# A change to a kernel

A Trainium2 kernel in raw Bass. Each change is traced through the code before it is run; then its result is given, and at the end why.

## The inputs

The reference program's inputs, by name, type and shape:

~~~text
x: float32 [8, 128, 16, 16]
L0_conv_Wq: float32 [128, 128]
L0_conv_bq: float32 [128]
L0_conv_Wk: float32 [128, 128]
L0_conv_bk: float32 [128]
L0_conv_Wv: float32 [128, 128]
L0_conv_bv: float32 [128]
L1_conv_w_in: float32 [256, 128]
L1_conv_b_in: float32 [256]
L1_conv_dw_w: float32 [224, 1, 7, 7]
L1_conv_dw_b: float32 [224]
L1_conv_pw0_w: float32 [64, 32]
L1_conv_pw0_b: float32 [64]
L1_conv_pw1_w: float32 [128, 64]
L1_conv_pw1_b: float32 [128]
L1_conv_w_out: float32 [128, 128]
L1_conv_b_out: float32 [128]
~~~

## The kernel

This version passes the check below.

~~~python
from contextlib import ExitStack
import concourse.bass as bass
from concourse import mybir
F32 = mybir.dt.float32
ALU = mybir.AluOpType
ACT = mybir.ActivationFunctionType
AX_X = mybir.AxisListType.X
C = 128
B, H, W = 8, 16, 16
HW = H * W
NTOK = B * HW
S = 4
GN = 4
K = 7
PAD = K // 2
GC = C // H
PITCH = W + PAD
ROW = 160
BW = B * W
CH = 512
NCH = NTOK // CH
IPC = CH // HW
QUAD = 4
EPS = 1e-5
POOL_CHUNKS = (0, 1)
POOL_RESIDUAL = (2, 3)
ACT_IMAGES = (3, 5, 7)
WARM = (6, 3, 6, 8, 3, 3, 6)
POOL_QUADS = (1, 2)
ACT_QUADS = (3, 4, 5)
COUT = 16
PW0_AFTER = 8
ROWS = IPC * H + (IPC - 1) * PAD
STACK = PAD + (ROWS + 2 * PAD) * PITCH
OFF_BLOCK = -1e30
DIMS = (C // 4, C // 2, C)
DVE_CH = 32
DVE_AT = DIMS[2] - DVE_CH
ACCS = 2
PARTS = ((0, 0, 4, 0, 32), (1, 0, 4, 0, 64), (1, 32, 4, 1, 0), (2, 0, DVE_AT // GC, 1, 32))
GROUPS = [(part, j) for part in PARTS for j in range(part[2])]
G0 = [[part[0] for part, _ in GROUPS].index(s) for s in range(3)]
NGR = [[part[0] for part, _ in GROUPS].count(s) for s in range(3)]
NG = sum(NGR)
NQ = NG // QUAD
EARLY = [("wq", C), ("wk", C), ("wv", C), ("ident", C), ("offmask", C), ("blk", GC),
         ("bq", 1), ("bk", 1), ("bv", 1), ("b_inA", 1), ("b_inB", 1), ("pw0_b", 1), ("pw1_b", 1),
         ("b_out", 1), ("eps", 1), ("dw_b", NG)]
LATE = [("dve_taps", K * K), ("dve_bias", 1), ("w_in", 2 * C), ("pw0", DIMS[1]), ("pw1", C), ("w_out", C)]
def columns(layout):
    at, out = 0, {}
    for name, n in layout:
        out[name] = (at, at + n)
        at += n
    return out, at
E_COL, E_N = columns(EARLY)
L_COL, L_N = columns(LATE)
def build(nc, x, gavg, early, late, taps, out):
    with ExitStack() as ctx:
        def sb(name, shape):
            return ctx.enter_context(nc.sbuf_tensor(name, shape, F32))
        def sem(name):
            return ctx.enter_context(nc.semaphore(name))
        x_sb = sb("x_sb", [C, B, H, W])
        x1 = sb("x1", [C, B, H, W])
        x1n = sb("x1n", [C, B, HW])
        g_sb = sb("g_sb", [C, C])
        e_sb = sb("e_sb", [C, E_N])
        l_sb = sb("l_sb", [C, L_N])
        taps_sb = sb("taps_sb", [C, NG, K, H])
        toep = sb("toep", [C, NG, K, GC, H])
        abcA = sb("abcA", [C, H, ROW])
        abcB = sb("abcB", [C, H, ROW])
        cin = sb("cin", [C, NG, ROW])
        cout = x1n[:, :, :].rearrange("p b n -> p (b n)").rearrange("p (g n) -> p g n", n=BW)
        dw = [sb("dw0", [C, H, BW]),
              x_sb[:, :, :, :].rearrange("p b h w -> p (b h w)").rearrange("p (h n) -> p h n", h=H),
              sb("dw2", [C, H, BW])]
        abcU = sb("abcU", [C, NCH, STACK])
        stack = sb("stack", [C, STACK])
        acc = sb("acc", [C, ACCS, ROWS, W])
        p0 = abcA[:, :, :].rearrange("p h r -> p (h r)")[0:DIMS[1], 0:NTOK].rearrange("p (k h n) -> p k h n", k=NCH, h=H)
        dwU = abcU[:, :, :].rearrange("p k n -> p (k n)")[:, 0:NCH * ROWS * W].rearrange(
            "p (k n) -> p k n", k=NCH)
        staged = sb("staged", [C, 2 * IPC, H, W])
        room = [[t[:, :, :].rearrange("p h n -> p (h n)"), 0] for t in (dw[0], dw[2])]
        def tmp(*shape):
            n = 1
            for d in shape:
                n *= d
            r = next(r for r in room if r[1] + n <= NTOK)
            at, r[1] = r[1], r[1] + n
            names = "abc"[:len(shape)]
            dims = {m: d for m, d in zip(names, shape)}
            return r[0][:, at:at + n].rearrange(f"p ({' '.join(names)}) -> p {' '.join(names)}", **dims)
        st = sb("st", [C, B, 6])
        colsum = tmp(B, H, S)
        sums = tmp(2, B, H)
        pairs = tmp(len(POOL_CHUNKS) * IPC, HW // 2)
        dev = sb("dev", [C, B, 2])
        dev2 = sb("dev2", [C, B, 2])
        vpart = sb("vpart", [C, B, 2])
        std = sb("std", [C, B])
        warm = sb("warm", [C, 3])
        a1 = sb("a1", [C, B])
        b1 = sb("b1", [C, B])
        scaled = tmp(2, B, H)
        normed = tmp(2, B, H)
        q_sb = tmp(C)
        k_sb = tmp(C)
        v_sb = tmp(C)
        score = tmp(C)
        nmax = sb("nmax", [C, 1])
        probs = tmp(C)
        rsum = sb("rsum", [C, 1])
        rinv = sb("rinv", [C, 1])
        pnorm = tmp(C)
        pT = tmp(C)
        o_sb = tmp(B, H)
        mdiff = sb("mdiff", [C, B])
        msum = sb("msum", [C, B])
        m2 = sb("m2", [C, B])
        rcen = tmp(B, H)
        rsq = sb("rsq", [C, B])
        within = sb("within", [C, B])
        vbias = sb("vbias", [C, 1])
        xrow = tmp(B, H)
        yrow = tmp(B, H)
        ysum = sb("ysum", [C, B])
        yd = tmp(B, H)
        yd2 = tmp(B, H)
        yq = sb("yq", [C, B])
        v2 = sb("v2", [C, B])
        std2 = sb("std2", [C, B])
        a2 = sb("a2", [C, B])
        b2 = sb("b2", [C, B])
        bank = [ctx.enter_context(nc.psum_tensor(f"bank{i}", [C, CH], F32)) for i in range(8)]
        conv_bank = [bank[4], bank[5], bank[6]]
        psM, psV = bank[6], bank[7]
        psQ, psK, psVt, psS = bank[0], bank[1], bank[2], bank[3]
        psP, psO = bank[4], bank[0]
        unread = bank[5]
        def ecol(name, rows=C):
            a, b = E_COL[name]
            return e_sb[0:rows, a:b]
        def lcol(name, rows=C):
            a, b = L_COL[name]
            return l_sb[0:rows, a:b]
        x_in = [sem(f"x_in{i}") for i in range(NCH)]
        gavg_in, early_in, late_in = sem("gavg_in"), sem("early_in"), sem("late_in")
        taps_in = [sem(f"taps_in{i}") for i in range(3)]
        pairs_done, colsum_pool = sem("pairs_done"), sem("colsum_pool")
        stats_done, mean_ps, vpart_done, var_ps = sem("stats_done"), sem("mean_ps"), sem("vpart_done"), sem("var_ps")
        std_done, std2_done = sem("std_done"), sem("std2_done")
        normed_done, qk_ps, v_ps, q_done, k_done, v_done = (
            sem("normed_done"), sem("qk_ps"), sem("v_ps"), sem("q_done"), sem("k_done"), sem("v_done"))
        score_ps, score_done, exp_done, pnorm_done = sem("score_ps"), sem("score_done"), sem("exp_done"), sem("pnorm_done")
        pT_ps, pT_done, o_ps = sem("pT_ps"), sem("pT_done"), sem("o_ps")
        ysum_done, mean2_ps, v2_done, var2_ps = sem("ysum_done"), sem("mean2_ps"), sem("v2_done"), sem("var2_ps")
        affine_done, vbias_done = sem("affine_done"), sem("vbias_done")
        x1n_dve, x1n_act = sem("x1n_dve"), sem("x1n_act")
        inA_ps, inB_ps, inA_done, inB_done = sem("inA_ps"), sem("inB_ps"), sem("inA_done"), sem("inB_done")
        toep_dve, toep_pool, toep_act = sem("toep_dve"), sem("toep_pool"), sem("toep_act")
        inU_done, stack_in, tap_step, stack_done, stack_back, moved = (
            sem("inU_done"), sem("stack_in"), sem("tap_step"), sem("stack_done"), sem("stack_back"), sem("moved"))
        p0_done = sem("p0_done")
        o_done, x1_pool, x1_biased, staged_done = sem("o_done"), sem("x1_pool"), sem("x1_biased"), sem("staged_done")
        cin_in = [sem(f"cin_in{g}") for g in range(NG)]
        conv_ps, conv_done = sem("conv_ps"), sem("conv_done")
        dw_in = [sem(f"dw_in{i}") for i in range(3)]
        h0_done, pw0_ps, h1_done, pw1_ps, h2_done, out_ps = (
            sem("h0_done"), sem("pw0_ps"), sem("h1_done"), sem("pw1_ps"), sem("h2_done"), sem("out_ps"))
        y_done = [sem("y_pool"), sem("y_dve")]
        stored = sem("stored")
        dve_step = sem("dve_step")
        pads_done, padsU_done = sem("pads_done"), sem("padsU_done")
        x1n_need = []
        for k in range(NCH):
            upto = range((k + 1) * IPC)
            x1n_need.append((len([b for b in upto if b not in ACT_IMAGES]), len([b for b in upto if b in ACT_IMAGES])))
        def inner(t):
            return t[:, :, PAD:PAD + B * PITCH].rearrange("p h (b s) -> p b h s", s=PITCH)[:, :, :, 0:W]
        def pair(t, k):
            return t[:, :, k * IPC * W:(k + 1) * IPC * W]
        def channels(tile, first, g):
            (_, _, n, _, _), j = GROUPS[g]
            return tile[first + j:first + j + n * (GC - 1) + 1:n, :, :]
        def send_back(queue, g):
            stage, first = GROUPS[g][0][0:2]
            queue.dma_start(channels(dw[stage], first, g), cout[:, g % COUT, :]).then_inc(dw_in[stage], 16)
        def cout_free(eng, g):
            if g >= COUT:
                s = GROUPS[g - COUT][0][0]
                eng.wait_ge(dw_in[s], 16 * NGR[s])
        def toep_ready(q):
            if q in POOL_QUADS:
                return toep_pool, POOL_QUADS.index(q) + 1
            if q in ACT_QUADS:
                return toep_act, ACT_QUADS.index(q) + 1
            return toep_dve, len([i for i in range(q + 1) if i not in POOL_QUADS + ACT_QUADS])
        block = ctx.enter_context(nc.Block())
        @block.sync
        def _(sp):
            for k in range(NCH):
                sp.dma_start(x_sb[:, k * IPC:(k + 1) * IPC, :, :].rearrange("c b h w -> c b (h w)"),
                             x[k * IPC:(k + 1) * IPC].rearrange("b c h w -> c b (h w)")).then_inc(x_in[k], 16)
            sp.dma_start(e_sb[:, :], early).then_inc(early_in, 16)
            for s in range(3):
                sp.dma_start(taps_sb[:, G0[s]:G0[s] + NGR[s]], taps[:, G0[s]:G0[s] + NGR[s]]).then_inc(taps_in[s], 16)
            sp.dma_start(l_sb[:, :], late).then_inc(late_in, 16)
            sp.wait_ge(pads_done, 1)
            for g in range(NG):
                tile, first = GROUPS[g][0][3:5]
                sp.wait_ge((inA_done, inB_done)[tile], NCH)
                sp.dma_start(cin[:, g, :], channels((abcA, abcB)[tile], first, g)).then_inc(cin_in[g], 16)
            sp.wait_ge(stack_done, 1)
            sp.dma_start(dwU[DVE_AT:C], acc[:, 0, :, :].rearrange("p h w -> p (h w)")).then_inc(stack_back, 16)
            for k in range(NCH):
                sp.wait_ge(y_done[k // 2], k % 2 + 1)
                sp.dma_start(out[k * IPC:(k + 1) * IPC].rearrange("b c h w -> c b (h w)"),
                             x1[:, k * IPC:(k + 1) * IPC, :, :].rearrange("c b h w -> c b (h w)")
                             ).then_inc(stored, 16)
            sp.wait_ge(stored, 16 * NCH)
        @block.gpsimd
        def _(pool):
            for k in POOL_CHUNKS:
                im = slice(k * IPC, (k + 1) * IPC)
                pool.wait_ge(x_in[k], 16)
                xs = x_sb[:, im].rearrange("p b h w -> p (b h w)").rearrange("p (n s) -> p n s", s=2)
                nc.gpsimd.tensor_tensor(pairs[:, im], xs[:, :, 0], xs[:, :, 1], ALU.add).then_inc(pairs_done, 1)
                pool.wait_ge(pairs_done, k + 1)
                ps = pairs[:, im].rearrange("p b n -> p (b n)").rearrange("p (n s) -> p n s", s=2)
                nc.gpsimd.tensor_tensor(colsum[:, im].rearrange("p b h v -> p (b h v)"), ps[:, :, 0], ps[:, :, 1],
                                        ALU.add).then_inc(colsum_pool, 1)
            nc.gpsimd.memset(abcA[:, :, :], 0.0)
            nc.gpsimd.memset(abcB[:, :, :], 0.0).then_inc(pads_done, 1)
            pool.wait_ge(early_in, 16)
            def matrices(q, blocks=range(GC)):
                for c in blocks:
                    ins = nc.gpsimd.tensor_scalar(
                        toep[:, q * QUAD:(q + 1) * QUAD, :, c, :], taps_sb[:, q * QUAD:(q + 1) * QUAD],
                        ecol("blk")[:, c:c + 1], 1.0, ALU.mult, ALU.mult)
                    if c == GC - 1:
                        ins.then_inc(toep_pool, 1)
            for q in POOL_QUADS[0:2]:
                if (q + 1) * QUAD > G0[1]:
                    pool.wait_ge(taps_in[1], 16)
                if q != POOL_QUADS[1]:
                    matrices(q)
                    continue
                matrices(q, range(0, 2))
                pool.wait_ge(o_done, 1)
                for k in POOL_RESIDUAL:
                    im = slice(k * IPC, (k + 1) * IPC)
                    nc.gpsimd.tensor_tensor(
                        x1[:, im].rearrange("p b h w -> p (b h) w"), x_sb[:, im].rearrange("p b h w -> p (b h) w"),
                        o_sb[:, im].rearrange("p b h -> p (b h)").unsqueeze(2).to_broadcast([C, IPC * H, W]),
                        ALU.add).then_inc(x1_pool, 1)
                nc.gpsimd.memset(abcU[:, :, :], 0.0).then_inc(padsU_done, 1)
                matrices(q, range(2, GC))
            pool.wait_ge(inU_done, NCH)
            pool.dma_start(stack[:, :], abcU[DVE_AT:C, :, :]).then_inc(stack_in, 16)
            pool.wait_ge(x1n_dve, B - len(ACT_IMAGES))
            pool.wait_ge(x1n_act, len(ACT_IMAGES))
            pool.wait_ge(x1_pool, len(POOL_RESIDUAL))
            for k in range(NCH):
                im = slice(k * IPC, (k + 1) * IPC)
                nc.gpsimd.tensor_scalar(x1[:, im], x1[:, im], ecol("b_out"), 1.0, ALU.add, ALU.mult
                                        ).then_inc(x1_biased, 1)
            for g in range(G0[2]):
                pool.wait_ge(conv_done, g + 1)
                send_back(pool, g)
                if g == G0[1] - 1:
                    pool.wait_ge(dw_in[0], 16 * NGR[0])
                    pool.wait_ge(inA_done, NCH)
                    for k in range(NCH):
                        at = pair(dw[0][0:DIMS[0]], k).rearrange("p h (b w) -> p b h w", w=W)
                        nc.gpsimd.tensor_tensor(at, inner(abcA)[0:DIMS[0], k * IPC:(k + 1) * IPC], at, ALU.mult
                                                ).then_inc(h0_done, 1)
            pool.wait_ge(dw_in[1], 16 * NGR[1])
            for k in range(NCH):
                pool.wait_ge(p0_done, k + 1)
                at = pair(dw[1][0:DIMS[1]], k)
                nc.gpsimd.tensor_tensor(at, p0[:, k], at, ALU.mult).then_inc(h1_done, 1)
            pool.wait_ge(x1_biased, NCH)
            for k in range(2):
                im = slice(k * IPC, (k + 1) * IPC)
                pool.wait_ge(staged_done, k + 1)
                nc.gpsimd.tensor_tensor(x1[:, im], x1[:, im], staged[:, im], ALU.add).then_inc(y_done[0], 1)
        @block.scalar
        def _(act):
            act.dma_start(g_sb[:, :], gavg).then_inc(gavg_in, 16)
            act.wait_ge(gavg_in, 16)
            nc.scalar.activation(warm[:, 0:1], g_sb[:, 0:1], ACT.Sqrt)
            act.wait_ge(early_in, 16)
            act.wait_ge(var_ps, 1)
            nc.scalar.activation(std[:, :], psV[:, 0:B], ACT.Sqrt, bias=ecol("eps")).then_inc(std_done, 1)
            nc.scalar.activation(warm[:, 1:2], g_sb[:, 0:1], ACT.Exp)
            act.wait_ge(qk_ps, 1)
            nc.scalar.activation(q_sb[:, :], psQ[:, 0:C], ACT.Identity, bias=ecol("bq")).then_inc(q_done, 1)
            act.wait_ge(qk_ps, 2)
            nc.scalar.activation(k_sb[:, :], psK[:, 0:C], ACT.Identity, bias=ecol("bk")).then_inc(k_done, 1)
            act.wait_ge(v_ps, 1)
            nc.scalar.copy(v_sb[:, :], psVt[:, 0:C]).then_inc(v_done, 1)
            act.wait_ge(score_done, 1)
            nc.scalar.activation(probs[:, :], score[:, :], ACT.Exp, bias=nmax[:, :], accum_out=rsum[:, :]
                                 ).then_inc(exp_done, 1)
            nc.scalar.activation(warm[:, 2:3], g_sb[:, 0:1], ACT.Sqrt)
            act.wait_ge(taps_in[2], 16)
            def matrices(q, c):
                ins = nc.scalar.activation(toep[:, q * QUAD:(q + 1) * QUAD, :, c, :],
                                           taps_sb[:, q * QUAD:(q + 1) * QUAD], ACT.Copy,
                                           scale=ecol("blk")[:, c:c + 1])
                if c == GC - 1:
                    ins.then_inc(toep_act, 1)
            for c in range(GC):
                matrices(ACT_QUADS[0], c)
            act.wait_ge(var2_ps, 1)
            nc.scalar.activation(std2[:, :], psV[:, 0:B], ACT.Sqrt, bias=ecol("eps"), scale=8.0 / (GN * HW)
                                 ).then_inc(std2_done, 1)
            act.wait_ge(affine_done, 1)
            for b in ACT_IMAGES:
                if b // IPC in POOL_RESIDUAL:
                    act.wait_ge(x1_pool, len(POOL_RESIDUAL))
                nc.scalar.activation(x1n[:, b, :], x1[:, b, :, :].rearrange("p h w -> p (h w)"), ACT.Identity,
                                     bias=b2[:, b:b + 1], scale=a2[:, b:b + 1]).then_inc(x1n_act, 1)
            act.wait_ge(pads_done, 1)
            for k in range(NCH):
                act.wait_ge(inA_ps, k + 1)
                nc.scalar.activation(inner(abcA)[0:DVE_AT, k * IPC:(k + 1) * IPC],
                                     bank[k][0:DVE_AT, :].rearrange("p (b h w) -> p b h w", b=IPC, h=H),
                                     ACT.Identity, bias=ecol("b_inA", DVE_AT)).then_inc(inA_done, 1)
            for k in range(NCH):
                act.wait_ge(inB_ps, k + 1)
                nc.scalar.activation(inner(abcB)[:, k * IPC:(k + 1) * IPC],
                                     bank[4 + k][:, :].rearrange("p (b h w) -> p b h w", b=IPC, h=H),
                                     ACT.Identity, bias=ecol("b_inB")).then_inc(inB_done, 1)
            act.wait_ge(inB_ps, NCH)
            for g in range(NG):
                cout_free(act, g)
                act.wait_ge(conv_ps, g + 1)
                nc.scalar.activation(cout[:, g % COUT, :], conv_bank[g % 3][:, 0:BW], ACT.Identity,
                                     bias=ecol("dw_b")[:, g:g + 1]).then_inc(conv_done, 1)
                if g >= G0[2]:
                    act.wait_ge(conv_done, g + 1)
                    send_back(act, g)
                if g < 2 * GC:
                    matrices(ACT_QUADS[1 + g // GC], g % GC)
                k = g - PW0_AFTER - 2
                if 0 <= k < NCH:
                    act.wait_ge(pw0_ps, k + 1)
                    nc.scalar.activation(p0[:, k], bank[k][0:DIMS[1], :].rearrange("p (h n) -> p h n", h=H),
                                         ACT.Identity, bias=ecol("pw0_b", DIMS[1])).then_inc(p0_done, 1)
            for k in range(2):
                act.wait_ge(out_ps, k + 1)
                nc.scalar.copy(staged[:, k * IPC:(k + 1) * IPC],
                               bank[4 + k][:, :].rearrange("p (h b w) -> p b h w", h=H, b=IPC)
                               ).then_inc(staged_done, 1)
        @block.vector
        def _(dve):
            steps = [0]
            def link(ins):
                steps[0] += 1
                ins.then_inc(dve_step, 1)
                dve.wait_ge(dve_step, steps[0])
            def matrices(q, blocks=range(GC)):
                s = max(i for i in range(3) if G0[i] <= q * QUAD)
                dve.wait_ge(taps_in[s], 16)
                for c in blocks:
                    ins = nc.vector.tensor_scalar(
                        toep[:, q * QUAD:(q + 1) * QUAD, :, c, :], taps_sb[:, q * QUAD:(q + 1) * QUAD],
                        ecol("blk")[:, c:c + 1], None, ALU.mult)
                    if c == GC - 1:
                        ins.then_inc(toep_dve, 1)
            for k in range(NCH):
                dve.wait_ge(x_in[k], 16)
                for b in range(k * IPC, (k + 1) * IPC):
                    nc.vector.bn_stats(st[:, b, :], x_sb[:, b, :, :].rearrange("p h w -> p (h w)")
                                       ).then_inc(stats_done, 1)
            def column_sums(k):
                im = slice(k * IPC, (k + 1) * IPC)
                return nc.vector.tensor_reduce(
                    colsum[:, im], x_sb[:, im].rearrange("p b h (v s) -> p b h v s", s=S), AX_X, ALU.add)
            column_sums(2)
            dve.wait_ge(stats_done, B)
            dve.wait_ge(mean_ps, 1)
            link(nc.vector.tensor_tensor(dev[:, :, :], st[:, :, 1:6:3],
                                         psM[:, 0:B].unsqueeze(2).to_broadcast([C, B, 2]), ALU.subtract))
            link(nc.vector.tensor_tensor(dev2[:, :, :], dev[:, :, :], dev[:, :, :], ALU.mult))
            nc.vector.scalar_tensor_tensor(vpart[:, :, :], st[:, :, 2:6:3], 2.0 / HW, dev2[:, :, :],
                                           ALU.mult, ALU.add).then_inc(vpart_done, 1)
            link(column_sums(3))
            dve.wait_ge(colsum_pool, len(POOL_CHUNKS))
            link(nc.vector.tensor_reduce(
                sums[:, 0, :, :], colsum[:, :, :, :].rearrange("p b (u s) v -> p (b u) v s", s=S), AX_X, ALU.add))
            dve.wait_ge(std_done, 1)
            link(nc.vector.reciprocal(a1[:, :], std[:, :]))
            nc.vector.scalar_tensor_tensor(b1[:, :], psM[:, 0:B], -1.0, a1[:, :], ALU.mult, ALU.mult)
            def normalise(half):
                link(nc.vector.tensor_tensor(scaled[:, half, :, :], sums[:, half, :, :],
                                             a1[:, :].unsqueeze(2).to_broadcast([C, B, H]), ALU.mult))
                nc.vector.scalar_tensor_tensor(normed[:, half, :, :], scaled[:, half, :, :], 1.0 / H,
                                               b1[:, :].unsqueeze(2).to_broadcast([C, B, H]),
                                               ALU.mult, ALU.add).then_inc(normed_done, 1)
            normalise(0)
            link(nc.vector.tensor_reduce(sums[:, 1, :, :], colsum[:, :, :, :], AX_X, ALU.add))
            normalise(1)
            dve.wait_ge(early_in, 16)
            link(nc.vector.tensor_tensor(mdiff[:, :], st[:, :, 1], st[:, :, 4], ALU.subtract))
            nc.vector.tensor_tensor(msum[:, :], st[:, :, 1], st[:, :, 4], ALU.add)
            nc.vector.tensor_tensor(m2[:, :], st[:, :, 2], st[:, :, 5], ALU.add)
            nc.vector.tensor_scalar(vbias[:, :], ecol("bv"), float(W), None, ALU.mult).then_inc(vbias_done, 1)
            link(nc.vector.tensor_tensor(mdiff[:, :], mdiff[:, :], mdiff[:, :], ALU.mult))
            link(nc.vector.scalar_tensor_tensor(rcen[:, :, :], msum[:, :].unsqueeze(2).to_broadcast([C, B, H]),
                                                -W / 2.0, sums[:, 1, :, :], ALU.mult, ALU.add))
            dve.wait_ge(score_ps, 1)
            link(nc.vector.scalar_tensor_tensor(score[:, :], psS[:, 0:C], float(C) ** -0.5, ecol("offmask"),
                                                ALU.mult, ALU.add))
            nc.vector.tensor_reduce(nmax[:, :], score[:, :], AX_X, ALU.max, negate=True).then_inc(score_done, 1)
            link(nc.vector.scalar_tensor_tensor(m2[:, :], mdiff[:, :], HW / 4.0, m2[:, :], ALU.mult, ALU.add))
            link(nc.vector.tensor_tensor(rcen[:, :, :], rcen[:, :, :], rcen[:, :, :], ALU.mult))
            link(nc.vector.tensor_reduce(rsq[:, :], rcen[:, :, :], AX_X, ALU.add))
            link(nc.vector.scalar_tensor_tensor(within[:, :], rsq[:, :], -1.0 / W, m2[:, :], ALU.mult, ALU.add))
            nc.vector.tensor_scalar(within[:, :], within[:, :], 0.0, None, ALU.max)
            dve.wait_ge(vbias_done, 1)
            nc.vector.tensor_scalar(xrow[:, :, :], sums[:, 1, :, :], 1.0 / W, vbias[:, :], ALU.mult, ALU.add)
            dve.wait_ge(exp_done, 1)
            link(nc.vector.reciprocal(rinv[:, :], rsum[:, :]))
            nc.vector.tensor_scalar(pnorm[:, :], probs[:, :], rinv[:, :], None, ALU.mult).then_inc(pnorm_done, 1)
            dve.wait_ge(pT_ps, 1)
            nc.vector.tensor_copy(pT[:, :], psP[:, 0:C]).then_inc(pT_done, 1)
            dve.wait_ge(o_ps, 1)
            link(nc.vector.scalar_tensor_tensor(yrow[:, :, :].rearrange("p b h -> p (b h)"), psO[:, 0:C], float(W),
                                                xrow[:, :, :].rearrange("p b h -> p (b h)"), ALU.mult, ALU.add))
            nc.vector.tensor_reduce(ysum[:, :], yrow[:, :, :], AX_X, ALU.add).then_inc(ysum_done, 1)
            nc.vector.tensor_scalar(o_sb[:, :, :].rearrange("p b h -> p (b h)"), psO[:, 0:C], ecol("bv"),
                                    float(W), ALU.add, ALU.mult).then_inc(o_done, 1)
            dve.wait_ge(o_done, 1)
            def residual(k):
                im = slice(k * IPC, (k + 1) * IPC)
                return nc.vector.tensor_tensor(
                    x1[:, im].rearrange("p b h w -> p (b h) w"), x_sb[:, im].rearrange("p b h w -> p (b h) w"),
                    o_sb[:, im].rearrange("p b h -> p (b h)").unsqueeze(2).to_broadcast([C, IPC * H, W]), ALU.add)
            residual(0)
            dve.wait_ge(mean2_ps, 1)
            link(nc.vector.scalar_tensor_tensor(yd[:, :, :], psM[:, 0:B].unsqueeze(2).to_broadcast([C, B, H]),
                                                -8.0 / (GN * H), yrow[:, :, :], ALU.mult, ALU.add))
            link(nc.vector.tensor_tensor(yd2[:, :, :], yd[:, :, :], yd[:, :, :], ALU.mult))
            link(nc.vector.tensor_reduce(yq[:, :], yd2[:, :, :], AX_X, ALU.add))
            nc.vector.scalar_tensor_tensor(v2[:, :], yq[:, :], float(W), within[:, :], ALU.mult, ALU.add
                                           ).then_inc(v2_done, 1)
            link(residual(1))
            dve.wait_ge(std2_done, 1)
            link(nc.vector.reciprocal(a2[:, :], std2[:, :]))
            ins = nc.vector.scalar_tensor_tensor(b2[:, :], psM[:, 0:B], -8.0 / (GN * H), a2[:, :],
                                                 ALU.mult, ALU.mult)
            ins.then_inc(affine_done, 1)
            dve.wait_ge(affine_done, 1)
            for b in range(B):
                if b == POOL_RESIDUAL[0] * IPC:
                    dve.wait_ge(x1_pool, len(POOL_RESIDUAL))
                if b not in ACT_IMAGES:
                    nc.vector.tensor_scalar(x1n[:, b, :], x1[:, b, :, :].rearrange("p h w -> p (h w)"),
                                            a2[:, b:b + 1], b2[:, b:b + 1], ALU.mult, ALU.add
                                            ).then_inc(x1n_dve, 1)
            dve.wait_ge(padsU_done, 1)
            for k in range(NCH):
                dve.wait_ge(inA_ps, k + 1)
                at = abcU[DVE_AT:C, k, PAD + PAD * PITCH:PAD + PAD * PITCH + W]
                at = bass.AP(at.tensor, at.offset, [at.ap[0], [(H + PAD) * PITCH, IPC], [PITCH, H], [1, W]])
                nc.vector.tensor_scalar(at, bank[k][DVE_AT:C, :].rearrange("p (b h w) -> p b h w", b=IPC, h=H),
                                        ecol("b_inA")[DVE_AT:C], None, ALU.add).then_inc(inU_done, 1)
                if k in (0, 2):
                    matrices(0, range(k // 2, k // 2 + 1))
            matrices(0, range(2, GC))
            dve.wait_ge(late_in, 16)
            dve.wait_ge(stack_in, 16)
            for n in range(K * K):
                at = stack[:, n // K * PITCH + n % K:n // K * PITCH + n % K + 1]
                src = bass.AP(at.tensor, at.offset, [at.ap[0], [PITCH, ROWS], [1, W]])
                dst = acc[:, n % ACCS, :, :]
                tap = lcol("dve_taps")[:, n:n + 1]
                if n == 0:
                    ins = nc.vector.tensor_scalar(dst, src, tap, lcol("dve_bias"), ALU.mult, ALU.add)
                elif n < ACCS:
                    ins = nc.vector.tensor_scalar(dst, src, tap, None, ALU.mult)
                else:
                    if (n - ACCS) % (ACCS - 1) == 0:
                        dve.wait_ge(tap_step, n - 1)
                    ins = nc.vector.scalar_tensor_tensor(dst, src, tap, dst, ALU.mult, ALU.add)
                ins.then_inc(tap_step, 1)
            dve.wait_ge(tap_step, K * K)
            for n in range(1, ACCS):
                ins = nc.vector.tensor_tensor(acc[:, 0, :, :], acc[:, 0, :, :], acc[:, n, :, :], ALU.add)
                if n < ACCS - 1:
                    link(ins)
            ins.then_inc(stack_done, 1)
            dve.wait_ge(stack_back, 16)
            for k in range(NCH):
                at = dwU[DVE_AT:C, k, 0:W]
                nc.vector.tensor_copy(
                    pair(dw[2][DVE_AT:C], k).rearrange("p h (b w) -> p b h w", w=W),
                    bass.AP(at.tensor, at.offset, [at.ap[0], [(H + PAD) * W, IPC], [W, H], [1, W]])
                    ).then_inc(moved, 1)
            dve.wait_ge(dw_in[2], 16 * NGR[2])
            dve.wait_ge(moved, NCH)
            for k in range(NCH):
                dve.wait_ge(pw1_ps, k + 1)
                nc.vector.scalar_tensor_tensor(
                    pair(dw[2], k), bank[k][:, :].rearrange("p (h n) -> p h n", h=H), ecol("pw1_b"),
                    pair(dw[2], k), ALU.add, ALU.mult).then_inc(h2_done, 1)
            dve.wait_ge(x1_biased, NCH)
            for k in range(2, NCH):
                im = slice(k * IPC, (k + 1) * IPC)
                dve.wait_ge(out_ps, k + 1)
                nc.vector.tensor_tensor(x1[:, im], x1[:, im],
                                        bank[4 + k][:, :].rearrange("p (h b w) -> p b h w", h=H, b=IPC), ALU.add
                                        ).then_inc(y_done[1], 1)
        @block.tensor
        def _(pe):
            mm = nc.tensor.matmul
            gavg = g_sb[:, :]
            def keep_warm(n):
                for _ in range(n):
                    mm(unread[:, 0:C], gavg, gavg, start=True, stop=True)
            pe.wait_ge(gavg_in, 16)
            keep_warm(WARM[0])
            pe.wait_ge(stats_done, B)
            mm(psM[:, 0:B], gavg, st[:, :, 1], start=True, stop=False)
            mm(psM[:, 0:B], gavg, st[:, :, 4], start=False, stop=True).then_inc(mean_ps, 1)
            keep_warm(WARM[1])
            pe.wait_ge(vpart_done, 1)
            mm(psV[:, 0:B], gavg, vpart[:, :, 0], start=True, stop=False)
            mm(psV[:, 0:B], gavg, vpart[:, :, 1], start=False, stop=True).then_inc(var_ps, 1)
            keep_warm(WARM[2])
            pe.wait_ge(early_in, 16)
            pe.wait_ge(normed_done, 1)
            mm(psQ[:, 0:C], ecol("wq"), normed[:, 0, :, :], start=True, stop=True).then_inc(qk_ps, 1)
            mm(psK[:, 0:C], ecol("wk"), normed[:, 0, :, :], start=True, stop=True).then_inc(qk_ps, 1)
            pe.wait_ge(normed_done, 2)
            mm(psVt[:, 0:C], normed[:, 1, :, :], ecol("wv"), start=True, stop=True).then_inc(v_ps, 1)
            pe.wait_ge(q_done, 1)
            pe.wait_ge(k_done, 1)
            mm(psS[:, 0:C], q_sb[:, :], k_sb[:, :], start=True, stop=True).then_inc(score_ps, 1)
            keep_warm(WARM[3])
            pe.wait_ge(pnorm_done, 1)
            nc.tensor.transpose(psP[:, 0:C], pnorm[:, :], ecol("ident")).then_inc(pT_ps, 1)
            pe.wait_ge(pT_done, 1)
            pe.wait_ge(v_done, 1)
            mm(psO[:, 0:C], v_sb[:, :], pT[:, :], start=True, stop=True).then_inc(o_ps, 1)
            keep_warm(WARM[4])
            pe.wait_ge(ysum_done, 1)
            mm(psM[:, 0:B], gavg, ysum[:, :], start=True, stop=True).then_inc(mean2_ps, 1)
            keep_warm(WARM[5])
            pe.wait_ge(v2_done, 1)
            mm(psV[:, 0:B], gavg, v2[:, :], start=True, stop=True).then_inc(var2_ps, 1)
            keep_warm(WARM[6])
            pe.wait_ge(late_in, 16)
            for k in range(NCH):
                pe.wait_ge(x1n_dve, x1n_need[k][0])
                if x1n_need[k][1]:
                    pe.wait_ge(x1n_act, x1n_need[k][1])
                mm(bank[k][:, :], lcol("w_in")[:, 0:C], x1n[:, k * IPC:(k + 1) * IPC, :], start=True, stop=True
                   ).then_inc(inA_ps, 1)
            for k in range(NCH):
                mm(bank[4 + k][:, :], lcol("w_in")[:, C:2 * C], x1n[:, k * IPC:(k + 1) * IPC, :],
                   start=True, stop=True).then_inc(inB_ps, 1)
            for g in range(NG):
                pe.wait_ge(cin_in[g], 16)
                if g % QUAD == 0:
                    pe.wait_ge(*toep_ready(g // QUAD))
                if g < 3:
                    pe.wait_ge(inB_done, g + 1)
                else:
                    pe.wait_ge(conv_done, g - 2)
                for kx in range(K):
                    rows = cin[:, g, 0:ROW - ROW % PITCH].rearrange("p (b s) -> p b s", s=PITCH)
                    src = bass.AP(rows.tensor, rows.offset + kx, [rows.ap[0], [PITCH, B], [1, W]])
                    last = mm(conv_bank[g % 3][:, 0:BW], toep[:, g, kx, :, :], src,
                              start=(kx == 0), stop=(kx == K - 1))
                last.then_inc(conv_ps, 1)
                if g == PW0_AFTER:
                    for k in range(NCH):
                        pe.wait_ge(h0_done, k + 1)
                        mm(bank[k][0:DIMS[1], :], lcol("pw0", DIMS[0]), pair(dw[0], k)[0:DIMS[0]], start=True, stop=True
                           ).then_inc(pw0_ps, 1)
            for k in range(NCH):
                pe.wait_ge(h1_done, k + 1)
                mm(bank[k][:, :], lcol("pw1", DIMS[1]), pair(dw[1], k)[0:DIMS[1]], start=True, stop=True
                   ).then_inc(pw1_ps, 1)
            pe.wait_ge(conv_done, NG)
            for k in range(NCH):
                pe.wait_ge(h2_done, k + 1)
                mm(bank[4 + k][:, :], lcol("w_out"), pair(dw[2], k), start=True, stop=True).then_inc(out_ps, 1)
def kernel(**inputs):
    import numpy as np
    import concourse.bacc as bacc
    from concourse.bass_utils import run_bass_kernel_spmd
    a = {k: np.ascontiguousarray(v) for k, v in inputs.items()}
    L0 = {k[8:]: v for k, v in a.items() if k.startswith("L0_conv_")}
    L1 = {k[8:]: v for k, v in a.items() if k.startswith("L1_conv_")}
    p = np.arange(C)
    same_group = (p[:, None] // GN == p[None, :] // GN)
    same_image = (p[:, None] // H == p[None, :] // H)
    early = np.zeros((C, E_N), np.float32)
    late = np.zeros((C, L_N), np.float32)
    def put(pack, cols, name, block):
        lo, hi = cols[name]
        pack[:block.shape[0], lo:lo + block.shape[1]] = block
    gavg = np.where(same_group, np.float32(1 / 8), np.float32(0))
    put(early, E_COL, "eps", np.full((C, 1), EPS, np.float32))
    put(early, E_COL, "ident", np.eye(C, dtype=np.float32))
    put(early, E_COL, "offmask", np.where(same_image, np.float32(0), np.float32(OFF_BLOCK)))
    put(early, E_COL, "blk", (p[:, None] // H == np.arange(GC)[None, :]).astype(np.float32))
    in_order = np.concatenate([np.arange(0, DVE_AT), np.arange(2 * C - DVE_CH, 2 * C),
                               np.arange(DVE_AT, 2 * C - DVE_CH)])
    w_in, b_in = L1["w_in"][in_order], L1["b_in"][in_order]
    for name, w in (("wq", L0["Wq"]), ("wk", L0["Wk"]), ("wv", L0["Wv"])):
        put(early, E_COL, name, w.T)
    for name, v in (("bq", L0["bq"]), ("bk", L0["bk"]), ("bv", L0["bv"]), ("b_inA", b_in[:C]),
                    ("b_inB", b_in[C:]), ("pw0_b", L1["pw0_b"]), ("pw1_b", L1["pw1_b"]),
                    ("b_out", L1["b_out"])):
        put(early, E_COL, name, v[:, None])
    for name, w in (("w_in", w_in), ("pw0", L1["pw0_w"]), ("pw1", L1["pw1_w"]), ("w_out", L1["w_out"])):
        put(late, L_COL, name, w.T)
    lo = E_COL["dw_b"][0]
    taps = np.zeros((GC, H, NG, K, H), np.float32)
    for g, ((stage, first, n, _, _), j) in enumerate(GROUPS):
        chan = sum(DIMS[:stage]) + first + j + n * np.arange(GC)
        early[:, lo + g] = np.repeat(L1["dw_b"][chan], H)
        for row_out in range(H):
            for row_in in range(max(0, row_out - PAD), min(H, row_out + PAD + 1)):
                taps[:, row_in, g, :, row_out] = L1["dw_w"][chan, 0, row_in - row_out + PAD, :]
    taps = taps.reshape(C, NG, K, H)
    first = sum(DIMS[:2]) + DVE_AT
    put(late, L_COL, "dve_taps", np.repeat(L1["dw_w"][first:first + DVE_CH, 0].reshape(DVE_CH, K * K), NCH, axis=0))
    put(late, L_COL, "dve_bias", np.repeat(L1["dw_b"][first:first + DVE_CH, None], NCH, axis=0))
    arrays = {"x": a["x"], "gavg": gavg, "early": early, "late": late, "taps": taps}
    nc = bacc.Bacc("TRN2", target_bir_lowering=False, num_devices=1)
    args = [nc.dram_tensor(f"in_{n}", v.shape, F32, kind="ExternalInput").ap() for n, v in arrays.items()]
    out = nc.dram_tensor("out_0", (B, C, H, W), F32, kind="ExternalOutput").ap()
    build(nc, *args, out)
    r = run_bass_kernel_spmd(nc, [{f"in_{n}": v for n, v in arrays.items()}], core_ids=[0])
    return r.results[0]["out_0"]
~~~

## The check

Each version is built for the chip and then run in the instruction-level simulator with its race detector on. The run must end, and the outputs must be finite and agree with the reference within bounds. A version can fail by a data race, a semaphore race, a deadlock, NaN or inf, wrong values, a read of memory that it has not written, or a refusal by the build. The simulator fills memory that was never written with NaN and refuses most reads of bytes that still belong to an earlier tile.

## Change 1, to the kernel above

~~~diff
--- before.py
+++ after.py
@@ -23,8 +23,8 @@
 QUAD = 4
 EPS = 1e-5
 POOL_CHUNKS = (0, 1)
-POOL_RESIDUAL = (2, 3)
-ACT_IMAGES = (3, 5, 7)
+POOL_RESIDUAL = (1, 2, 3)
+ACT_IMAGES = (1, 3, 6)
 WARM = (6, 3, 6, 8, 3, 3, 6)
 POOL_QUADS = (1, 2)
 ACT_QUADS = (3, 4, 5)
@@ -188,6 +188,12 @@
         def send_back(queue, g):
             stage, first = GROUPS[g][0][0:2]
             queue.dma_start(channels(dw[stage], first, g), cout[:, g % COUT, :]).then_inc(dw_in[stage], 16)
+        def pw0_out(k):
+            return bank[k][k % 2 * DIMS[1]:(k % 2 + 1) * DIMS[1], :]
+        def image(t, b):
+            return t[:, :, b * W:(b + 1) * W]
+        def last_out(b):
+            return bank[4 + b // IPC][:, b % IPC * HW:(b % IPC + 1) * HW].rearrange("p (h w) -> p h w", h=H)
         def cout_free(eng, g):
             if g >= COUT:
                 s = GROUPS[g - COUT][0][0]
@@ -213,14 +219,16 @@
                 tile, first = GROUPS[g][0][3:5]
                 sp.wait_ge((inA_done, inB_done)[tile], NCH)
                 sp.dma_start(cin[:, g, :], channels((abcA, abcB)[tile], first, g)).then_inc(cin_in[g], 16)
+                if g == 1:
+                    sp.wait_ge(inU_done, NCH)
+                    sp.dma_start(stack[:, :], abcU[DVE_AT:C, :, :]).then_inc(stack_in, 16)
             sp.wait_ge(stack_done, 1)
             sp.dma_start(dwU[DVE_AT:C], acc[:, 0, :, :].rearrange("p h w -> p (h w)")).then_inc(stack_back, 16)
-            for k in range(NCH):
-                sp.wait_ge(y_done[k // 2], k % 2 + 1)
-                sp.dma_start(out[k * IPC:(k + 1) * IPC].rearrange("b c h w -> c b (h w)"),
-                             x1[:, k * IPC:(k + 1) * IPC, :, :].rearrange("c b h w -> c b (h w)")
-                             ).then_inc(stored, 16)
-            sp.wait_ge(stored, 16 * NCH)
+            for first, end, done, n in [(0, 2, 0, 1), (2, 4, 0, 2), (4, 6, 1, 2), (6, 7, 1, 3), (7, 8, 1, 4)]:
+                sp.wait_ge(y_done[done], n)
+                sp.dma_start(out[first:end].rearrange("b c h w -> c b (h w)"),
+                             x1[:, first:end].rearrange("c b h w -> c b (h w)")).then_inc(stored, 16)
+            sp.wait_ge(stored, 16 * 5)
         @block.gpsimd
         def _(pool):
             for k in POOL_CHUNKS:
@@ -258,8 +266,6 @@
                         ALU.add).then_inc(x1_pool, 1)
                 nc.gpsimd.memset(abcU[:, :, :], 0.0).then_inc(padsU_done, 1)
                 matrices(q, range(2, GC))
-            pool.wait_ge(inU_done, NCH)
-            pool.dma_start(stack[:, :], abcU[DVE_AT:C, :, :]).then_inc(stack_in, 16)
             pool.wait_ge(x1n_dve, B - len(ACT_IMAGES))
             pool.wait_ge(x1n_act, len(ACT_IMAGES))
             pool.wait_ge(x1_pool, len(POOL_RESIDUAL))
@@ -321,7 +327,7 @@
             act.wait_ge(affine_done, 1)
             for b in ACT_IMAGES:
                 if b // IPC in POOL_RESIDUAL:
-                    act.wait_ge(x1_pool, len(POOL_RESIDUAL))
+                    act.wait_ge(x1_pool, POOL_RESIDUAL.index(b // IPC) + 1)
                 nc.scalar.activation(x1n[:, b, :], x1[:, b, :, :].rearrange("p h w -> p (h w)"), ACT.Identity,
                                      bias=b2[:, b:b + 1], scale=a2[:, b:b + 1]).then_inc(x1n_act, 1)
             act.wait_ge(pads_done, 1)
@@ -349,12 +355,11 @@
                 k = g - PW0_AFTER - 2
                 if 0 <= k < NCH:
                     act.wait_ge(pw0_ps, k + 1)
-                    nc.scalar.activation(p0[:, k], bank[k][0:DIMS[1], :].rearrange("p (h n) -> p h n", h=H),
+                    nc.scalar.activation(p0[:, k], pw0_out(k).rearrange("p (h n) -> p h n", h=H),
                                          ACT.Identity, bias=ecol("pw0_b", DIMS[1])).then_inc(p0_done, 1)
             for k in range(2):
-                act.wait_ge(out_ps, k + 1)
-                nc.scalar.copy(staged[:, k * IPC:(k + 1) * IPC],
-                               bank[4 + k][:, :].rearrange("p (h b w) -> p b h w", h=H, b=IPC)
+                act.wait_ge(out_ps, (k + 1) * IPC)
+                nc.scalar.copy(staged[:, k * IPC:(k + 1) * IPC].rearrange("p b h w -> p (b h w)"), bank[4 + k][:, :]
                                ).then_inc(staged_done, 1)
         @block.vector
         def _(dve):
@@ -419,16 +424,16 @@
             nc.vector.tensor_reduce(nmax[:, :], score[:, :], AX_X, ALU.max, negate=True).then_inc(score_done, 1)
             link(nc.vector.scalar_tensor_tensor(m2[:, :], mdiff[:, :], HW / 4.0, m2[:, :], ALU.mult, ALU.add))
             link(nc.vector.tensor_tensor(rcen[:, :, :], rcen[:, :, :], rcen[:, :, :], ALU.mult))
-            link(nc.vector.tensor_reduce(rsq[:, :], rcen[:, :, :], AX_X, ALU.add))
-            link(nc.vector.scalar_tensor_tensor(within[:, :], rsq[:, :], -1.0 / W, m2[:, :], ALU.mult, ALU.add))
-            nc.vector.tensor_scalar(within[:, :], within[:, :], 0.0, None, ALU.max)
-            dve.wait_ge(vbias_done, 1)
-            nc.vector.tensor_scalar(xrow[:, :, :], sums[:, 1, :, :], 1.0 / W, vbias[:, :], ALU.mult, ALU.add)
             dve.wait_ge(exp_done, 1)
             link(nc.vector.reciprocal(rinv[:, :], rsum[:, :]))
             nc.vector.tensor_scalar(pnorm[:, :], probs[:, :], rinv[:, :], None, ALU.mult).then_inc(pnorm_done, 1)
+            nc.vector.tensor_reduce(rsq[:, :], rcen[:, :, :], AX_X, ALU.add)
+            dve.wait_ge(vbias_done, 1)
+            link(nc.vector.tensor_scalar(xrow[:, :, :], sums[:, 1, :, :], 1.0 / W, vbias[:, :], ALU.mult, ALU.add))
             dve.wait_ge(pT_ps, 1)
             nc.vector.tensor_copy(pT[:, :], psP[:, 0:C]).then_inc(pT_done, 1)
+            link(nc.vector.scalar_tensor_tensor(within[:, :], rsq[:, :], -1.0 / W, m2[:, :], ALU.mult, ALU.add))
+            nc.vector.tensor_scalar(within[:, :], within[:, :], 0.0, None, ALU.max)
             dve.wait_ge(o_ps, 1)
             link(nc.vector.scalar_tensor_tensor(yrow[:, :, :].rearrange("p b h -> p (b h)"), psO[:, 0:C], float(W),
                                                 xrow[:, :, :].rearrange("p b h -> p (b h)"), ALU.mult, ALU.add))
@@ -441,7 +446,6 @@
                 return nc.vector.tensor_tensor(
                     x1[:, im].rearrange("p b h w -> p (b h) w"), x_sb[:, im].rearrange("p b h w -> p (b h) w"),
                     o_sb[:, im].rearrange("p b h -> p (b h)").unsqueeze(2).to_broadcast([C, IPC * H, W]), ALU.add)
-            residual(0)
             dve.wait_ge(mean2_ps, 1)
             link(nc.vector.scalar_tensor_tensor(yd[:, :, :], psM[:, 0:B].unsqueeze(2).to_broadcast([C, B, H]),
                                                 -8.0 / (GN * H), yrow[:, :, :], ALU.mult, ALU.add))
@@ -449,7 +453,7 @@
             link(nc.vector.tensor_reduce(yq[:, :], yd2[:, :, :], AX_X, ALU.add))
             nc.vector.scalar_tensor_tensor(v2[:, :], yq[:, :], float(W), within[:, :], ALU.mult, ALU.add
                                            ).then_inc(v2_done, 1)
-            link(residual(1))
+            link(residual(0))
             dve.wait_ge(std2_done, 1)
             link(nc.vector.reciprocal(a2[:, :], std2[:, :]))
             ins = nc.vector.scalar_tensor_tensor(b2[:, :], psM[:, 0:B], -8.0 / (GN * H), a2[:, :],
@@ -457,8 +461,8 @@
             ins.then_inc(affine_done, 1)
             dve.wait_ge(affine_done, 1)
             for b in range(B):
-                if b == POOL_RESIDUAL[0] * IPC:
-                    dve.wait_ge(x1_pool, len(POOL_RESIDUAL))
+                if b // IPC in POOL_RESIDUAL:
+                    dve.wait_ge(x1_pool, POOL_RESIDUAL.index(b // IPC) + 1)
                 if b not in ACT_IMAGES:
                     nc.vector.tensor_scalar(x1n[:, b, :], x1[:, b, :, :].rearrange("p h w -> p (h w)"),
                                             a2[:, b:b + 1], b2[:, b:b + 1], ALU.mult, ALU.add
@@ -504,18 +508,15 @@
                     ).then_inc(moved, 1)
             dve.wait_ge(dw_in[2], 16 * NGR[2])
             dve.wait_ge(moved, NCH)
-            for k in range(NCH):
-                dve.wait_ge(pw1_ps, k + 1)
+            for b in range(B):
+                dve.wait_ge(pw1_ps, b // IPC + 1)
                 nc.vector.scalar_tensor_tensor(
-                    pair(dw[2], k), bank[k][:, :].rearrange("p (h n) -> p h n", h=H), ecol("pw1_b"),
-                    pair(dw[2], k), ALU.add, ALU.mult).then_inc(h2_done, 1)
+                    image(dw[2], b), image(bank[b // IPC][:, :].rearrange("p (h n) -> p h n", h=H), b % IPC),
+                    ecol("pw1_b"), image(dw[2], b), ALU.add, ALU.mult).then_inc(h2_done, 1)
             dve.wait_ge(x1_biased, NCH)
-            for k in range(2, NCH):
-                im = slice(k * IPC, (k + 1) * IPC)
-                dve.wait_ge(out_ps, k + 1)
-                nc.vector.tensor_tensor(x1[:, im], x1[:, im],
-                                        bank[4 + k][:, :].rearrange("p (h b w) -> p b h w", h=H, b=IPC), ALU.add
-                                        ).then_inc(y_done[1], 1)
+            for b in range(B // 2, B):
+                dve.wait_ge(out_ps, b + 1)
+                nc.vector.tensor_tensor(x1[:, b], x1[:, b], last_out(b), ALU.add).then_inc(y_done[1], 1)
         @block.tensor
         def _(pe):
             mm = nc.tensor.matmul
@@ -582,16 +583,16 @@
                 if g == PW0_AFTER:
                     for k in range(NCH):
                         pe.wait_ge(h0_done, k + 1)
-                        mm(bank[k][0:DIMS[1], :], lcol("pw0", DIMS[0]), pair(dw[0], k)[0:DIMS[0]], start=True, stop=True
+                        mm(pw0_out(k), lcol("pw0", DIMS[0]), pair(dw[0], k)[0:DIMS[0]], start=True, stop=True
                            ).then_inc(pw0_ps, 1)
             for k in range(NCH):
                 pe.wait_ge(h1_done, k + 1)
                 mm(bank[k][:, :], lcol("pw1", DIMS[1]), pair(dw[1], k)[0:DIMS[1]], start=True, stop=True
                    ).then_inc(pw1_ps, 1)
             pe.wait_ge(conv_done, NG)
-            for k in range(NCH):
-                pe.wait_ge(h2_done, k + 1)
-                mm(bank[4 + k][:, :], lcol("w_out"), pair(dw[2], k), start=True, stop=True).then_inc(out_ps, 1)
+            for b in range(B):
+                pe.wait_ge(h2_done, b + 1)
+                mm(last_out(b), lcol("w_out"), image(dw[2], b), start=True, stop=True).then_inc(out_ps, 1)
 def kernel(**inputs):
     import numpy as np
     import concourse.bacc as bacc
~~~

### Trace

1. The hunks, in the diff's order.
 - Constants: `POOL_RESIDUAL` becomes (1, 2, 3) and `ACT_IMAGES` becomes (1, 3, 6). This touches `x1`, `x1n`, `x1_pool` and `x1n_need`.
 - Helpers: `pw0_out` takes half the partitions of bank k, `image` one image of 16 columns, `last_out` 256 columns of bank 4 + b//2.
 - Sync: the `stack` load moves here after g == 1, and the output goes out in five stores on `y_done` and `stored`.
 - GpSimd: loses `inU_done` and the `stack` load.
 - Scalar: finer `x1_pool` waits, `pw0_out` read, `staged` copied flat on `out_ps` 2 and 4.
 - Vector: `rsq`, `xrow` and `within` move, `residual(1)` is dropped, and h2 and the last add go per image.
 - Tensor: pw0 goes to `pw0_out`, w_out to `last_out` per image.

2. Residual counts. IPC is 2. GpSimd increments `x1_pool` to 1, 2, 3 for chunks 1, 2, 3. Scalar takes b = 1 (chunk 0, no pool wait), b = 3 (wait 1), b = 6 (wait 3). Vector takes 0, 2, 4, 5, 7 and waits 1 at b = 2, 2 at b = 4 and 3 at b = 6. Chunk 0 comes from `link(residual(0))`, before `affine_done`, which Scalar awaits. `x1n_need` is (1,1), (2,2), (4,2), (5,3). GpSimd then waits for 5, 3 and 3. Every chunk has one writer, and each reader has a wait.

3. Does GpSimd read chunk 1 of `x_sb` and `o_sb` in order? `pool.wait_ge(o_done, 1)` stands before the loop, and Vector reached `o_done` only after waiting on all `x_in`. Later writes into `x_sb` as `dw[1]` are issued by GpSimd after the three `x1n`/`x1_pool` waits, which cover Vector's `residual(0)` as well.

4. Vector's moved lines. `rcen` is linked twice before `rsq` reads it. `rsq` is unlinked, but the `xrow` after it is linked, and ScalarE/VectorE queues are strict FIFO by the Trainium skill's PSUM page; the wait on the later step follows `rsq`. `within` reads `rsq` and the linked `m2`. `vbias_done` precedes `xrow`, and `xrow` is linked before `yrow`. `exp_done` depends on `score_done`, which was issued earlier, so no cycle forms.

5. The `stack` load. Sync waits `inU_done` 4 after cin 0 and 1. Vector's inU needs `inA_ps` and `padsU_done`, and neither needs a cin after g = 1, so there is no deadlock. The zero pads come from GpSimd's memset, ordered by `padsU_done` into Vector and by `inU_done` into Sync. The shapes hold 32·4·782 and 128·782 elements, both 100096; Sync already issues the opposite reshaping copy for `dwU`. That later write into `abcU` follows `stack_done`, which follows `stack_in`.

6. pw0 at partitions 64:128 of banks 1 and 3. Vector's inU read `bank[k][DVE_AT:C, :]`, partitions 96:128, and GpSimd's `inU_done` wait is gone. Can pw0 overwrite unread values? The Tensor queue at g = 0 waits `toep_dve` 1. That increment is on c = 7 of `matrices(0, range(2, GC))`, issued after all four inU instructions on Vector's FIFO queue. So those reads precede the first convolution, and hence pw0 at g = 8. Scalar's reads of partitions 0:96 are covered by `inA_done` 4 before h0. Closed.

7. Operands of pw0. lhsT is 32 by 64, the output starts at partition 64, a column position the tensor engine page allows. Scalar reads PSUM at 64:128 and writes `p0` at 0:64 with a bias at 0:64; all start at quadrant boundaries with 64 lanes. `p0` overwrites `abcA` only after `conv_ps` 11, after all pw0 and thus all h0 reads.

8. Data layout of the end. `image(dw[2], b)` is [C, 16, 16] in h, w order; `last_out(b)` is the same shape in a contiguous half bank. So bank 4 holds b, h, w flat, which is what the flat `staged` copy expects. For h2, b = 0 reads `bank[0]` columns 0:16 of each 32-wide row, b = 7 reads bank 3 columns 16:32. Values agree.

9. End counts. h2 gives 8 increments, w_out gives 8. Scalar waits 2 and 4, full banks. `y_done[0]` reaches 2 and `y_done[1]` reaches 4; the stores wait 1, 2, 2, 3, 4 and the final wait is 80. No count is short.

10. Banks of the last products. Tensor runs `pe.wait_ge(h2_done, b + 1)` and writes `last_out(b)`. Vector runs `dve.wait_ge(out_ps, b + 1)` and reads `last_out(b)`. For b = 4 Vector needs `out_ps` 5 and reads bank 6 columns 0:256. Product 5 writes bank 6 columns 256:512 and needs only `h2_done` 6, which has already been reached. What orders product 5 against add 4? `out_ps` 5 says nothing of product 5, and Tensor never waits on Vector's add. The same holds for b = 6 and product 7 in bank 7: `out_ps` 7 admits the add while product 7, released by `h2_done` 8, may still be writing. The removed form waited for a whole-bank product, so reader and writer stood in different banks.

11. Does the disjointness of columns save it? The bytes are disjoint, so the numbers would be right. The PSUM page of the Trainium skill says that a TensorE write and a VectorE read collide in one bank and quadrant even at disjoint columns, and that the guard belongs on bank and quadrant. Both accesses cover all four quadrants. It may be missed in time: Vector finishes h2 for images 6 and 7 after releasing product 5, and performs adds 4 and 5 before add 6. That is scheduling luck rather than an order.

12. Chunks 0 and 1 have no such pair: Scalar waits 2 for bank 4 and 4 for bank 5. pw1 fills bank k with one matmul before h2 reads it, so h2 is free of it too.

13. Weighing. Residuals, moved stack load, pw0 halves, layouts and counts close. One fault remains: adds 4 and 6 read half a bank while products 5 and 7 may write its other half, with no semaphore between. If the detector judges order by bank, it reports a PSUM conflict; if only by bytes or by actual overlap in time, the version may pass. The forecast is a data race on banks 6 or 7, with considerable doubt.

Verdict before the run: it fails with a data race (chance of passing: 45 in 100).

### Result

The version failed with a data race.

~~~text
PsumBankConflict: PSUM bank conflict (core 0): DVE READ(bank6) and the earlier PE WRITE(bank6) both use PSUM bank 6, partitions 0-31, and nothing orders them: the earlier instruction is PE instruction #237 and engine DVE is only synchronized with PE instructions through #236.
Prior Instruction I-956 :  PE Matmult wait:S[h2_done]>=6 out=[dt.float32@bank6_set+256:[[512, 128], [1, 256]]] in=[dt.float32@dw2_set+80:[[2048, 128], [128, 16], [1, 16]], dt.float32@l_sb_set+498:[[626, 128], [1, 128]]] start_tensor_calc=True stop_tensor_calc=True tile_size=(128, 128) tile_position=(0, 0)  update:S[out_ps]++1
Current Instruction I-620 : DVE TensorTensor wait:S[out_ps]>=5 out=[dt.float32@x1_set+1024:[[2048, 128], [1, 256]]] in=[dt.float32@x1_set+1024:[[2048, 128], [1, 256]], dt.float32@bank6_set:[[512, 128], [1, 256]]] op=AluOpType.add  update:S[y_dve]++1
~~~

## Trying a fix

Step 10 found this fault. PE #237 is product 5, waiting `h2_done` 6 and writing bank 6 from column 256; the DVE add waits `out_ps` 5, synchronizing only through #236. Waiting for both products of a bank, 6 and then 8, also covers bank 7.

~~~diff
--- before.py
+++ after.py
@@ -516,5 +516,5 @@
             dve.wait_ge(x1_biased, NCH)
             for b in range(B // 2, B):
-                dve.wait_ge(out_ps, b + 1)
+                dve.wait_ge(out_ps, (b // IPC + 1) * IPC)
                 nc.vector.tensor_tensor(x1[:, b], x1[:, b], last_out(b), ALU.add).then_inc(y_done[1], 1)
         @block.tensor
~~~

The waits become 6, 6, 8 and 8, so each add follows both products of its bank. Tensor needs only `h2_done`, all eight of which Vector releases before these adds, so no deadlock arises. Image adds, `y_done` counts and the five stores stay unchanged. Scalar already waits for full banks 4 and 5. The remaining risk is a second fault hidden behind the first, perhaps in the pw0 halves or moved statistics, but their order closes on recounting. Chance of passing: 90 in 100.

The patched version passed the check.

The pass confirms that waits of 6, 6, 8 and 8 give the order the check asks for; the patched version was not run on a chip. The patch cures the fault. It gives up the overlap of add 4 with product 5 and of add 6 with product 7, while the eight products and Vector's four adds stay per image and the five stores stay as change 1 made them. The pw0 halves and moved lines passed only together, so no hunk is proven alone.

## Why change 1 failed

The deciding rule is the Trainium skill's PSUM page, which the check applies: guard by bank and quadrant, even at disjoint columns. In the older kernel one matmul filled a whole bank before `out_ps` let Vector read it, so no later product entered that bank. By that page a chip is at risk too: an overlap raises `PSUM_COLLISION`, and the read mostly returns wrong data. Whether these two would overlap in time was not run.

The trace in hindsight. The forecast was right. Step 10 decided it with the pair that the check then reported, and step 11 gave the bank and quadrant rule. One sentence goes too far: step 11's "so the numbers would be right" follows from disjoint bytes alone, but by the PSUM page a read that collides on a chip mostly returns wrong data, at disjoint columns too. The result settles the doubt in step 13: the detector asks for an order on the bank, and disjoint columns did not excuse the pair. The pair in bank 7 was not reported, since the run stopped at bank 6; the patched version orders both pairs, and its pass showed no second fault.

To carry over. When a whole-bank matmul is split into several with a counted wait each, check that no later matmul into the same bank and quadrants can still be unordered with a Vector or Scalar access, read or write, that the earlier count released.
